# A change to a kernel

A Trainium2 kernel in raw Bass. Each change is traced through the code before it is run; then its result is given, and at the end why.

## The inputs

From the reference program:

~~~python
kernel_name = 'mk_gnn_preln_d4_gnn_r8_4d7754'
~~~

The reference program's inputs, by name, type and shape:

~~~text
x: float32 [12500, 64]
src: int32 [212500]
dst: int32 [212500]
edge_type_65: int32 [212500]
edge_weight: float32 [212500]
edge_weight1: float32 [212500, 1]
node_vec1: float32 [12500, 1]
L0_gnn_kernel: float32 [64, 64]
L0_gnn_bias: float32 [64]
L1_gnn_W: float32 [64, 64]
L1_gnn_b: float32 [64]
L1_gnn_w1: float32 [130, 64]
L1_gnn_b1: float32 [64]
L1_gnn_w2: float32 [64, 64]
L1_gnn_b2: float32 [64]
L1_gnn_w3: float32 [64, 1]
L1_gnn_b3: float32 [1]
L1_gnn_gamma: float32 [64]
L1_gnn_beta: float32 [64]
L2_gnn_W1: float32 [64, 64]
L2_gnn_a_src1: float32 [8, 8]
L2_gnn_a_dst1: float32 [8, 8]
L2_gnn_b1: float32 [64]
L2_gnn_W2: float32 [64, 64]
L2_gnn_a_src2: float32 [8, 8]
L2_gnn_a_dst2: float32 [8, 8]
L2_gnn_b2: float32 [64]
L2_gnn_W3: float32 [64, 64]
L2_gnn_a_src3: float32 [8, 8]
L2_gnn_a_dst3: float32 [8, 8]
L2_gnn_b3: float32 [64]
L3_gnn_W: float32 [2, 65, 64, 64]
L3_gnn_root: float32 [2, 64, 64]
L3_gnn_bias: float32 [2, 64]
L3_gnn_res_W: float32 [2, 64, 64]
L3_gnn_res_b: float32 [2, 64]
~~~

## The kernel

This version passes the check below. Parts that the changes do not touch are left out, as marked.

~~~python
from contextlib import ExitStack
import concourse.bass as bass
from concourse import mybir
F32, I32, BF16 = mybir.dt.float32, mybir.dt.int32, mybir.dt.bfloat16
ALU, ACT, AX = mybir.AluOpType, mybir.ActivationFunctionType, mybir.AxisListType
ENG = mybir.EngineType
ds = bass.ds
P = 128
N, E, D = 12500, 212500, 64
H = 8
R = 65
RT = R + 2
K = 8
CE = K * P
ET = 1664
EB = ET // P
EP = ET * P
CHUNKS = ET // K
NT = 100
NR = NT * P
G = 4
NB = 98
BT = 1768
BCHUNKS = BT // K
RW = 72
NW = 8
KA = 5
CLEARS = 48
ZERO = BT * RW // CLEARS
# ... lines 30 to 39 left out
class Chain:
    def __init__(self, eng, sem, base=0):
        self.eng, self.sem, self.base, self.n = eng, sem, base, 0
    def __call__(self, ins):
        self.n += 1
        ins.then_inc(self.sem, 1)
        self.eng.wait_ge(self.sem, self.base + self.n)
# ... lines 47 to 65 left out
def skewed(eng, first, second, count=CHUNKS):
    first(0, 0, 0)
    last = (count - 1) // 2
    with eng.Fori(0, last) as i:
        first(i * 2 + 1, 1, i)
        second(i * 2, 0, i)
        first(i * 2 + 2, 0, i + 1)
        second(i * 2 + 1, 1, i)
    if count % 2 == 0:
        first(count - 1, 1, last)
# ... lines 76 to 79 left out
def rounds(eng, steps, count=CHUNKS):
    def turn(t, i, q):
        for step, lead in steps:
            if not isinstance(t, int) or 0 <= t + lead < count:
                step(t + lead, (q + lead) % 4, i + (q + lead) // 4)
    for t in range(-max(lead for _, lead in steps), 0):
        turn(t, t // 4, t % 4)
    full = (count - max(lead for _, lead in steps)) // 4
    with eng.Fori(0, full) as i:
        for q in range(4):
            turn(i * 4 + q, i, q)
    for t in range(4 * full, count):
        turn(t, t // 4, t % 4)
def bases(nc, engine, base, c, first=0, count=K, top=N, per=K):
    _, regs = nc.values_load_multi_w_load_instructions(
        base[0:1, ds(c * per + first, count)], engines=(engine,), min_val=0, max_val=top,
# ... lines 96 to 101 left out
class Phase:
# ... lines 103 to 112 left out
    def sem(self, name):
        self.used.append(self.nc.alloc_semaphore(f"{self.name}_{name}"))
        return self.used[-1]
    def sems(self, names):
        return [self.sem(n) for n in names.split()]
    def sb(self, name, shape, dt=F32):
        return self.stack.enter_context(self.nc.sbuf_tensor(f"{self.name}_{name}", shape, dt))
    def ps(self, name, shape, dt=F32):
        return self.stack.enter_context(self.nc.psum_tensor(f"{self.name}_{name}", shape, dt))
def floor_by(chain, v, out, x, n):
# ... lines 123 to 136 stand in the diff
        rel16, in16 = (g.node[:, :, :].rearrange("p t d -> p (t d)")[:, n * EB * P // 2:(n + 1) * EB * P // 2].bitcast(
            BF16).rearrange("p (g e) -> p g e", e=P) for n in range(2))
        first_tile = ph.sb("first_tile", [P, EB, 1])
        dstf = g.sort[:, DST, :]
        turn = [ph.ps(f"turn{n}", [P, 512]) for n in range(4)]
        src_r, dst_r, prev_r, next_r, type_r = range(5)
        flat = EP - E
        with nc.Block() as block:
            @block.gpsimd
            def _(pool):
                nc.gpsimd.iota(g.iota[:, :], [[1, P]], base=0, channel_multiplier=0,
                               allow_small_or_imprecise_dtypes=True).then_inc(const, 1)
                nc.gpsimd.iota(g.lane[:, 0:1], [[0, 1]], base=0, channel_multiplier=1,
                               allow_small_or_imprecise_dtypes=True).then_inc(const, 1)
                nc.gpsimd.memset(g.ident[:, :], 0.0).then_inc(const, 1)
                nc.gpsimd.memset(g.upper[:, :], 1.0).then_inc(const, 1)
                nc.gpsimd.memset(g.heads[:, :], 1.0).then_inc(const, 1)
                pool.wait_ge(const, 5)
                nc.gpsimd.affine_select(out=g.ident[:, :], in_=g.ident[:, :], compare_op=ALU.not_equal,
                                        fill=1.0, base=0, pattern=[[-1, P]], channel_multiplier=1).then_inc(const, 1)
                nc.gpsimd.affine_select(out=g.upper[:, :], in_=g.upper[:, :], compare_op=ALU.is_gt,
                                        fill=0.0, base=0, pattern=[[1, P]], channel_multiplier=-1).then_inc(const, 1)
                hv = g.heads[:, 0:D].rearrange("p (h c) -> p h c", h=H)
                nc.gpsimd.affine_select(out=hv, in_=hv, compare_op=ALU.is_equal, fill=0.0, base=0,
                                        pattern=[[-1, H], [0, D // H]], channel_multiplier=1).then_inc(const, 1)
                iv = g.heads[:, D:D + 2 * H].rearrange("p (a h) -> p a h", a=2)
                nc.gpsimd.affine_select(out=iv, in_=iv, compare_op=ALU.is_equal, fill=0.0, base=0,
                                        pattern=[[0, 2], [-1, H]], channel_multiplier=1).then_inc(const, 1)
                pool.wait_ge(const, 9)
# ... lines 166 to 171 stand in the diff
                             (g.ew_p, g.ew), (g.ew1_p, g.ew1.rearrange("e o -> (e o)"))):
                    sp.dma_start(d[16:16 + E].rearrange("(a b) -> a b", a=20), a.rearrange("(a b) -> a b", a=20)
                                 ).then_inc(loaded, 16)
                sp.wait_ge(padded, 5)
                for d, p in ((g.src_p, 0), (g.dst_p, 0), (g.type_p, 1)):
                    sp.dma_start(d[16 + E:16 + EP].rearrange("(a b) -> a b", b=4), padi[0:flat // 4, 4 * p:4 * p + 4]
                                 ).then_inc(loaded, 16)
                for d in (g.ew_p, g.ew1_p):
                    sp.dma_start(d[16 + E:16 + EP].rearrange("(a b) -> a b", b=4), padf[0:flat // 4, 0:4]
                                 ).then_inc(loaded, 16)
                for at in (0, 16 + EP):
                    sp.dma_start(g.dst_p[at:at + 16].rearrange("(a b) -> a b", a=4), padi[0:4, 8:12]).then_inc(loaded, 16)
                sp.wait_ge(loaded, 12 * 16)
                for n, (d, off) in enumerate(((g.src_p, 16), (g.dst_p, 16), (g.dst_p, 15), (g.dst_p, 17),
# ... lines 186 to 203 stand in the diff
                nc.vector.memset(padi[:, 0:4], N).then_inc(padded, 1)
# ... lines 205 to 210 stand in the diff
                dve.wait_ge(rows_in, 7 * 16)
                for n in range(5):
                    chain(nc.vector.tensor_copy(rows[n][:, :, :], raw[n][:, :, :]))
                chain(nc.vector.tensor_tensor(rel16[:, :, :], rows[dst_r][:], rows[dst_r][:, :, 0:1].broadcast_to([P, EB, P]),
                                              ALU.subtract))
                chain(nc.vector.tensor_tensor(begins[:, :, :], rows[dst_r][:], rows[prev_r][:], ALU.not_equal))
                chain(nc.vector.tensor_tensor(rows[next_r][:], rows[dst_r][:], rows[next_r][:], ALU.not_equal))
                chain(nc.vector.tensor_scalar(mask[:, 1], rows[next_r][:], -BIG, None, ALU.mult))
                floor_by(chain, nc.vector, first_tile[:, :, :], rows[dst_r][:, :, 0:1], P)
                chain(nc.vector.tensor_scalar(first_tile[:, :, :], first_tile[:, :, :], float(P), None, ALU.mult))
                chain(nc.vector.tensor_tensor(in16[:, :, :], rows[dst_r][:], first_tile[:, :, :].broadcast_to([P, EB, P]),
                                              ALU.subtract))
                nc.vector.tensor_scalar(mask[:, 0], begins[:, :, :], -BIG, None, ALU.mult).then_inc(stored, 1)
                bank = 0
                for t, field in ((g.edges, SRC), (g.sort, DST), (g.edges, TYPE), (g.sort, EW), (g.sort, EW1),
                                 (g.edges, END)):
                    for b in range(0, EB, 4):
                        w = min(4, EB - b) * P
                        o = t[:, field, b * P:b * P + w]
                        dve.wait_ge(turned, bank + 1)
                        nc.vector.tensor_copy(o, turn[bank % 2][:, 0:w]).then_inc(copied, 1)
                        bank += 1
                dve.wait_ge(copied, bank)
                nc.vector.tensor_copy(g.base[0:1, :], dstf[0:1, :]).then_inc(copied, 1)
                for n, o in enumerate(range(0, ET, 512)):
                    w = min(512, ET - o)
                    dve.wait_ge(turned, bank + 1 + n)
                    nc.vector.tensor_tensor(g.edges[:, REL, o:o + w], dstf[:, o:o + w], turn[2 + n % 2][:, 0:w],
                                            ALU.subtract).then_inc(copied, 1)
                dve.wait_ge(copied, bank + 5)
# ... lines 241 to 244 left out
            def _(pe):
                pe.wait_ge(const, 9)
                pe.wait_ge(step, 8)
                bank = 0
                for src in (rows[src_r], rows[dst_r], rows[type_r], raw[5], raw[6], rows[next_r]):
                    for b in range(0, EB, 4):
                        if bank >= 2:
                            pe.wait_ge(copied, bank - 1)
                        for k in range(b, min(b + 4, EB)):
# ... lines 254 to 257 left out
                pe.wait_ge(copied, bank)
                pe.wait_ge(padded, 1)
                for n, o in enumerate(range(0, ET, 512)):
                    w = min(512, ET - o)
                    if n >= 2:
                        pe.wait_ge(copied, bank + 1 + n - 1)
                    nc.tensor.matmul(turn[2 + n % 2][:, 0:w], g.ones[0:1, :], dstf[0:1, o:o + w], start=True,
                                     stop=True).then_inc(turned, 1)
def power(nc, g, act, asked, given, n, data):
    act.wait_ge(asked, n)
    nc.scalar.activation(g.root[:, 0, :], data, ACT.Ln).then_inc(given, 1)
    act.wait_ge(given, 2 * n - 1)
    nc.scalar.activation(g.root[:, 0, :], g.root[:, 0, :], ACT.Exp, scale=-0.5).then_inc(given, 1)
def ask_power(nc, g, dve, chain, asked, given, n, data, exponent):
    dve.sem_inc(asked, 1)
    dve.wait_ge(given, 2 * n)
# ... lines 274 to 282 left out
def layernorm_relu(nc, g, dve, chain, x, h, sq, stat, asked, given, n=1):
# ... lines 284 to 287 left out
    chain(v.tensor_tensor(sq[:, :, :], h, h, ALU.mult))
    chain(v.tensor_reduce(stat[:, 1, :], sq[:, :, :], AX.X, ALU.add))
    chain(v.tensor_scalar(stat[:, 1, :], stat[:, 1, :], 1.0 / D, 1e-5, ALU.mult, ALU.add))
    ask_power(nc, g, dve, chain, asked, given, n, stat[:, 1, :], -0.5)
    chain(v.tensor_tensor(h, h, spread(stat[:, 1, :], D), ALU.mult))
    chain(v.tensor_scalar(h, h, 0.0, None, ALU.max))
def nodes_view(t, cols=slice(0, D)):
# ... lines 295 to 316 stand in the diff
            def _(act):
                power(nc, g, act, asked, given, 1, stat[:, 1, :])
def project(nc, g, name, weights, stores, first=None, dots=None, split=None, split_cols=slice(D + H, D + 2 * H),
            keep=None):
    cols = len(weights) * D
    extra = 2 * H if dots else 0
    groups = NT // G
    with Phase(nc, name) as ph:
        (w_in, staged, turned, turned_c, hidden, hidden_c, made, made_c, dotted) = ph.sems(
            "w_in staged turned turned_c hidden hidden_c made made_c dotted")
        step, mark, mark_a = ph.sems("step mark mark_a")
        put = [ph.sem(f"put{s}") for s in range(2)]
        puts = len(stores) + (split is not None)
        wide = split_cols.stop - split_cols.start
        parts, rest = ph.sb("parts", [P, 2, G, 3, wide], BF16), ph.sb("rest", [P, G, wide])
# ... lines 332 to 342 left out
        loads = sum(m is not None for m in weights) + (2 if first else 0) + (2 if dots else 0)
        with nc.Block() as block:
            @block.sync
            def _(sp):
# ... lines 347 to 350 left out
                if first:
                    sp.dma_start(w1[:, :], first[0]).then_inc(w_in, 16)
                    sp.dma_start(b1[:, :], first[1].unsqueeze(1)).then_inc(w_in, 16)
# ... lines 354 to 387 left out
            def _(dve):
# ... lines 389 to 392 left out
                def head(t, s, i):
                    dve.wait_ge(turned, ready(t))
                    dve.wait_ge(hidden if first else made, free2(t))
                    nc.vector.tensor_copy(ft[:, s, :], psf[s][:, :]).then_inc(turned_c, 1)
                def tail(t, s, i):
# ... lines 398 to 408 left out
                    if splits:
# ... lines 410 to 416 left out
                        chain(nc.vector.tensor_copy(p2, rest[:, :, :]))
# ... lines 418 to 420 left out
            def _(pe):
# ... lines 422 to 430 left out
                def tail(t, s, i):
# ... lines 432 to 434 left out
                    if first:
# ... lines 436 to 452 left out
def prime(eng, ph, g, sems):
    spot = ph.sb("prime", [1, len(sems), 16])
    for n, sem in enumerate(sems):
        eng.dma_start(spot[0:1, n, :], g.w["L0_gnn_bias"][16 * n:16 * n + 16].unsqueeze(0)).then_inc(sem, 16)
def bucket_places(nc, g):
    with Phase(nc, "hist") as ph:
        split, counted, kept, mark_a = ph.sems("split counted kept mark_a")
        step, asked, told, turned, taken, numbered, stored = ph.sems("step asked told turned taken numbered stored")
# ... lines 461 to 463 left out
        hi, first = ph.sb("hi", [1, BT]), ph.sb("first", [1, BCHUNKS])
        tile_no, begun = ph.sb("tile_no", [NB, BT]), ph.sb("begun", [NB, BT], BF16)
        place, rest = ph.sb("place", [P, EB, NB]), ph.sb("rest", [P, EB, NB])
        parts = ph.sb("parts", [P, 3, EB, NB], BF16)
        ps_n = [ph.ps(f"n{s}", [P, 512]) for s in range(2)]
        ps_h = [ph.ps(f"h{s}", [P, 512]) for s in range(2)]
        ps_t = [ph.ps(f"t{s}", [P, 512]) for s in range(4)]
        pieces = [(n, o, min(512, BT - o)) for n, o in enumerate(range(0, BT, 512))]
        groups = [(n, 4 * n, min(4, EB - 4 * n)) for n in range((EB + 3) // 4)]
        with nc.Block() as block:
            @block.gpsimd
# ... lines 475 to 480 stand in the diff
                def body(c, s, i):
                    dve.wait_ge(counted, free2(c))
                    nc.vector.tensor_tensor(one[:, s], repeat(g.iota[:, 0:NB], K),
                                            spread(g.sort[:, HI, ds(c * K, K)], NB), ALU.is_equal).then_inc(split, 1)
                pairs(dve, body)
            @block.tensor
            def _(pe):
                pe.sem_inc(counted, START)
                def body(c, s, i):
                    pe.wait_ge(split, ready(c))
                    pe.wait_ge(kept, free2(c))
                    for k in range(K):
                        last = nc.tensor.matmul(ps_n[s][0:NB, k:k + 1], one[:, s, k, :], g.ones16[:, 0:1], start=True,
                                                stop=True)
                    last.then_inc(counted, 1)
                pairs(pe, body)
            @block.scalar
            def _(act):
                act.sem_inc(kept, START)
                def body(c, s, i):
                    act.wait_ge(counted, ready(c))
                    alone(act, mark_a)
                    nc.scalar.activation(cnt[:, ds(c * K, K)], ps_n[s][0:NB, 0:K], ACT.Copy).then_inc(kept, 1)
                pairs(act, body)
        with nc.Block() as block:
            @block.vector
            def _(dve):
                v = nc.vector
                chain = Chain(dve, step)
# ... lines 510 to 514 left out
                dve.sem_inc(asked, 1)
# ... lines 516 to 522 left out
                dve.sem_inc(asked, 1)
# ... lines 524 to 527 left out
                chain(v.tensor_tensor(rest[:, :, :], place[:, :, :], parts[:, 0], ALU.subtract))
                chain(v.tensor_copy(parts[:, 1], rest[:, :, :]))
                chain(v.tensor_tensor(rest[:, :, :], rest[:, :, :], parts[:, 1], ALU.subtract))
                chain(v.tensor_copy(parts[:, 2], rest[:, :, :]))
# ... lines 532 to 542 left out
            def _(pe):
                pe.wait_ge(asked, 1)
                nc.tensor.matmul(ps_n[0][0:NB, 0:1], g.upper[0:NB, 0:NB], col[:, 0:1], start=True, stop=True).then_inc(told, 1)
                pe.wait_ge(asked, 2)
# ... lines 547 to 557 left out
            def _(sp):
                sp.wait_ge(taken, 1)
                for a in range(3):
                    sp.dma_start(g.place_rows[a, :].rearrange("(j p b) -> p j b", p=P, b=NB), parts[:, a]).then_inc(stored, 16)
                sp.wait_ge(stored, 48)
def edges_ordered(nc, g):
    with Phase(nc, "order") as ph:
        (turned, looked, weighed, filled, members, counted, count_c, split, ranked, placed) = ph.sems(
            "turned looked weighed filled members counted count_c split ranked placed")
        step_c, step_p, opened, cleared, inverted, kept, mark_a = ph.sems(
            "step_c step_p opened cleared inverted kept mark_a")
        rel_in, win, landed = ([ph.sem(f"{n}{q}") for q in range(4)] for n in ("rel_in", "win", "landed"))
# ... lines 570 to 592 left out
        with nc.Block() as block:
# ... lines 594 to 600 left out
                    sp.dma_start(place[:, s, :], g.place_rows[:, ds(c * (K * NB), K * NB)]).then_inc(win[q], 16)
                    for k, b in enumerate(bases(nc, ENG.SP, g.base, c)):
                        sp.dma_start(table[:, s, k, :], g.gcn_table16[ds(b, P), :]).then_inc(win[q], 16)
                rounds(sp, [(load, 0)])
                sp.dma_start(g.edges_kept, g.edges[:, :, :].rearrange("p f t -> p (f t)")).then_inc(kept, 16)
                sp.dma_start(g.base_kept, g.base[:, :]).then_inc(kept, 16)
                sp.wait_ge(kept, 32)
# ... lines 608 to 614 stand in the diff
                    pool.sem_inc(opened, 1)
                    for k in range(K):
                        nc.gpsimd.indirect_dma_start(g.bucket[:, :],
                                                     bass.IndirectOffsetOnAxis(ap=index[:, q, k:k + 1], axis=0),
                                                     rec[:, q, k, :], None).then_inc(landed[q], 16)
                rounds(pool, [(send, 0)])
# ... lines 621 to 623 left out
            def _(act):
                for q in (weighed, filled):
                    act.sem_inc(q, START)
                act.wait_ge(cleared, 3)
# ... lines 628 to 642 left out
            def _(dve):
# ... lines 644 to 646 left out
                v.memset(counts[:, :], 0.0).then_inc(cleared, 1)
                v.memset(rec[:, :, :, :], 0.0).then_inc(cleared, 1)
                v.tensor_copy(iota, g.iota[:, :]).then_inc(cleared, 1)
                dve.wait_ge(cleared, 3)
# ... lines 651 to 669 left out
                def add(k):
                    def step(c, q, i):
# ... lines 672 to 759 left out
            def _(dve):
                chain = Chain(dve, inverted)
                chain(nc.vector.tensor_scalar(g.node[:, :, 0:R], g.node[:, :, 0:R], 1.0, None, ALU.max))
                chain(nc.vector.reciprocal(g.node[:, :, 0:R], g.node[:, :, 0:R]))
            @block.sync
            def _(sp):
                sp.wait_ge(inverted, 2)
                sp.dma_start(nodes_view(g.inv_count, slice(0, R)), g.node[:, :, 0:R]).then_inc(kept, 16)
                sp.wait_ge(kept, 48)
def sum_gcn(nc, g):
    with Phase(nc, "gsum") as ph:
        members, apart, drawn, rest0, part2, summed, added, sorted_c, cleared, turned, copied, stored = ph.sems(
            "members apart drawn rest0 part2 summed added sorted_c cleared turned copied stored")
        mark_a, mark_p = ph.sems("mark_a mark_p")
        rec_in = [ph.sem(f"rec_in{q}") for q in range(4)]
# ... lines 775 to 777 left out
        rest, last_part = ph.sb("rest", [P, 2, K, D]), ph.sb("last_part", [P, 2, K, D], BF16)
# ... lines 779 to 781 left out
        rows = g.bucket.rearrange("(n p k) f -> n p (k f)", p=P, k=K)
# ... lines 783 to 788 left out
        with nc.Block() as block:
            @block.sync
            def _(sp):
                def load(c, q, i):
                    sp.wait_ge(summed, free4(c))
                    sp.wait_ge(sorted_c, free4(c))
                    sp.dma_start(rec[:, q].rearrange("p k f -> p (k f)"),
                                 rows[ds(c, 1), :, :].rearrange("o p f -> (o p) f")).then_inc(rec_in[q], 16)
                rounds(sp, [(load, 0)], BCHUNKS)
# ... lines 798 to 819 left out
            def _(dve):
# ... lines 821 to 823 left out
                v.memset(zeros[:, :], 0.0).then_inc(cleared, 1)
                v.memset(g.sums[:, :, :], 0.0).then_inc(cleared, 1)
                dve.wait_ge(cleared, 2)
# ... lines 827 to 848 left out
            def _(pe):
                pe.sem_inc(summed, START)
                pe.wait_ge(cleared, 1)
# ... lines 852 to 868 left out
        with nc.Block() as block:
            @block.tensor
            def _(pe):
                for n, o, w in tiles:
                    if n >= 2:
                        pe.wait_ge(copied, n - 1)
                    nc.tensor.transpose(ps_lo[n % 2][0:w, 0:P], g.sorted[:, 2, o:o + w], g.ident[:, :]).then_inc(turned, 1)
            @block.scalar
            def _(act):
                for n, o, w in tiles:
                    act.wait_ge(turned, n + 1)
                    nc.scalar.activation(lo16[0:w, n, :], ps_lo[n % 2][0:w, 0:P], ACT.Copy).then_inc(copied, 1)
            @block.sync
            def _(sp):
                full = BT // P
                sp.wait_ge(copied, len(tiles))
                sp.dma_start(g.lo_rows[0:full * P * P].rearrange("(n p e) -> p n e", p=P, e=P), lo16[:, 0:full, :]
                             ).then_inc(stored, 16)
                sp.dma_start(g.lo_rows[full * P * P:BT * P].rearrange("(p e) -> p e", e=P), lo16[0:BT - full * P, full, :]
                             ).then_inc(stored, 16)
                sp.wait_ge(stored, 32)
def after_gcn(nc, g):
    with Phase(nc, "gcn_end") as ph:
        loaded, step, stored, done, asked, given = ph.sems("loaded step stored done asked given")
        x, total, stat = ph.sb("x", [P, NT, D]), g.sums, ph.sb("stat", [P, 2, NT])
        bias = ph.sb("bias", [P, D])
        with nc.Block() as block:
            @block.sync
            def _(sp):
                sp.dma_start(x[:, :, :], nodes_view(g.xs)).then_inc(loaded, 16)
                sp.dma_start(bias[:, :], g.w["L0_gnn_bias"].partition_broadcast(P)).then_inc(loaded, 16)
                sp.wait_ge(done, 1)
                sp.dma_start(nodes_view(g.xs), x[:, :, :]).then_inc(stored, 16)
                sp.wait_ge(stored, 16)
            @block.vector
            def _(dve):
                chain = Chain(dve, step)
                dve.wait_ge(loaded, 32)
                chain(nc.vector.tensor_tensor(total[:, :, :], total[:, :, :], repeat(bias[:, :], NT), ALU.add))
                chain(nc.vector.tensor_scalar(total[:, :, :], total[:, :, :], 0.0, None, ALU.max))
                chain(nc.vector.tensor_tensor(x[:, :, :], x[:, :, :], total[:, :, :], ALU.add))
                dve.sem_inc(done, 1)
                layernorm_relu(nc, g, dve, chain, x, g.node[:, :, 0:D], total, stat, asked, given)
            @block.scalar
            def _(act):
                power(nc, g, act, asked, given, 1, stat[:, 1, :])
# ... lines 915 to 918 left out
def hyperbolic_in(nc, g):
    with Phase(nc, "log") as ph:
        step, ready_x, stored, asked, given, logs = ph.sems("step ready_x stored asked given logs")
        sq, rest, stat = ph.sb("sq", [P, NT, D]), g.sums, ph.sb("stat", [P, 5, NT])
        x = g.node
        d, t, q, yn = (stat[:, n, :] for n in range(4))
        with nc.Block() as block:
            @block.sync
            def _(sp):
                sp.wait_ge(ready_x, 1)
                sp.dma_start(nodes_view(g.hyp_dst), sq[:, :, :]).then_inc(stored, 16)
                sp.wait_ge(stored, 16)
            @block.scalar
            def _(act):
                power(nc, g, act, asked, given, 1, q)
                act.wait_ge(ready_x, 2)
                nc.scalar.activation(d, t, ACT.Ln, bias=1.0).then_inc(logs, 1)
                power(nc, g, act, asked, given, 2, yn)
# ... lines 937 to 965 left out
def edges_hyperbolic(nc, g):
    w = g.w
    with Phase(nc, "hyp") as ph:
        (staged, gather_at, turned, looked, squared, rooted, argued, geo, joined, h_kept, flat, flat_c, members) = ph.sems(
# ... lines 970 to 988 left out
        part, rest = ph.sb("part", [P, 2, K, D]), ph.sb("rest", [P, 2, K, D])
# ... lines 990 to 1006 left out
        with nc.Block() as block:
# ... lines 1008 to 1025 left out
            def _(pool):
                def gather(c, q, i):
                    pool.wait_ge(joined, free4(c))
                    pool.wait_ge(h_kept, free4(c))
                    pool.wait_ge(gather_at, ready(c))
                    pool.sem_inc(opened, 1)
                    for k in range(K):
                        nc.gpsimd.indirect_dma_start(
                            from_dst[:, q, k, :], None, g.hyp_dst[:, :],
                            bass.IndirectOffsetOnAxis(ap=src_at[:, q, k:k + 1], axis=0)).then_inc(got[q], 16)
                rounds(pool, [(gather, 0)], BCHUNKS)
# ... lines 1037 to 1092 left out
            def _(dve):
# ... lines 1094 to 1181 left out
                def first_rest(c, q, i):
                    dve.wait_ge(weighted, ready(c))
                    whole = flat_of(part[:, q % 2])
                    v.tensor_tensor(flat_of(rest[:, q % 2]), whole, upper(whole), ALU.subtract).then_inc(rest0, 1)
                def third_part(c, q, i):
                    dve.wait_ge(rest0, ready(c))
                    whole = flat_of(rest[:, q % 2])
                    v.tensor_tensor(flat_of(last_part[:, q % 2]), whole, upper(whole), ALU.subtract).then_inc(part2, 1)
                def pair_d1(c, q, i):
                    dve.wait_ge(geo, ready(c))
                    whole = pair[:, q, 0:2, :].rearrange("p a r -> p (a r)")
# ... lines 1193 to 1208 left out
            def _(pe):
# ... lines 1210 to 1215 left out
                def look(c, q, i):
# ... lines 1217 to 1220 left out
                    for k in range(K):
                        own = g.here[:, ds(regs[k], 1), :, :].rearrange("p o a d -> p (o a) d")
# ... lines 1223 to 1274 left out
def columns_to_nodes(nc, g, outer, sums, rows, ps):
    with Phase(nc, outer.name + "_turn") as ph:
        turned, copied = ph.sems("turned copied")
        with nc.Block() as block:
            @block.tensor
            def _(pe):
                for t in range(NT // G):
                    if t >= 2:
                        pe.wait_ge(copied, t - 1)
                    for j in range(G):
                        at = (t * G + j) * P
                        last = nc.tensor.transpose(ps[t % 2][:, j * rows:(j + 1) * rows], sums[0:rows, at:at + P],
                                                   g.ident[0:rows, 0:rows])
                    last.then_inc(turned, 1)
            @block.vector
            def _(dve):
                for t in range(NT // G):
                    dve.wait_ge(turned, t + 1)
                    nc.vector.tensor_copy(g.node[:, t * G:(t + 1) * G, 0:rows],
                                          ps[t % 2][:, 0:G * rows].rearrange("p (j r) -> p j r", j=G)).then_inc(copied, 1)
def after_hyperbolic(nc, g):
    with Phase(nc, "hyp_end") as ph:
        loaded, step, stored, done, asked, given, acted = ph.sems("loaded step stored done asked given acted")
        x, y, stat = ph.sb("x", [P, NT, D]), g.sums, ph.sb("stat", [P, 4, NT])
# ... lines 1299 to 1304 left out
            def _(sp):
                sp.dma_start(x[:, :, :], nodes_view(g.xs)).then_inc(loaded, 16)
                sp.dma_start(h, nodes_view(g.hyp_dst, slice(2 * D, 3 * D))).then_inc(loaded, 16)
                sp.dma_start(gamma[:, :], g.w["L1_gnn_gamma"].partition_broadcast(P)).then_inc(loaded, 16)
                sp.dma_start(beta[:, :], g.w["L1_gnn_beta"].partition_broadcast(P)).then_inc(loaded, 16)
                sp.wait_ge(done, 4)
                sp.dma_start(nodes_view(g.xs), x[:, :, :]).then_inc(stored, 16)
                sp.wait_ge(stored, 16)
            @block.scalar
            def _(act):
                power(nc, g, act, asked, given, 1, stat[:, 1, :])
                power(nc, g, act, asked, given, 2, stat[:, 2, :])
                act.wait_ge(done, 2)
                nc.scalar.activation(stat[:, 3, :], stat[:, 2, :], ACT.Tanh, scale=0.5).then_inc(acted, 1)
                act.wait_ge(done, 3)
                nc.scalar.activation(y[:, :, :], y[:, :, :], ACT.Silu).then_inc(acted, 1)
                power(nc, g, act, asked, given, 3, stat[:, 1, :])
# ... lines 1322 to 1361 left out
def edges_attention(nc, g, name):
    with Phase(nc, name) as ph:
# ... lines 1364 to 1367 left out
        step_a, step_b, step_c, opened, cleared, mark_a, mark_p, far_off, far = ph.sems(
# ... lines 1369 to 1371 left out
        rows = D + 2 * H
# ... lines 1373 to 1393 left out
        with nc.Block() as block:
# ... lines 1395 to 1410 left out
            def _(pool):
                def gather(c, q, i):
                    pool.wait_ge(filled, free4(c))
                    pool.wait_ge(gather_at, ready(c))
                    pool.sem_inc(opened, 1)
                    for k in range(K):
                        nc.gpsimd.indirect_dma_start(
                            from_src[:, q, k, :], None, g.gat_src[:, :],
                            bass.IndirectOffsetOnAxis(ap=src_at[:, q, k:k + 1], axis=0)).then_inc(got[q], 16)
                rounds(pool, [(gather, 0)])
# ... lines 1421 to 1468 left out
            def _(dve):
# ... lines 1470 to 1535 left out
                def add(k):
                    def step(c, q, i):
# ... lines 1538 to 1554 left out
            def _(pe):
# ... lines 1556 to 1558 left out
                def read_dst(c, q, i):
# ... lines 1560 to 1564 left out
                    for k in range(K):
                        own = g.gat_here[:, ds(regs[k], 2), :, :]
# ... lines 1567 to 1587 left out
                def product(h):
                    def step(c, q, i):
# ... lines 1590 to 1600 left out
def after_attention(nc, g, name, bias, last):
    with Phase(nc, name) as ph:
        loaded, step, stored, done, asked, given, exps = ph.sems("loaded step stored done asked given exps")
        tab, ad = ph.sb("tab", [P, NT, D + H]), ph.sb("ad", [P, NT, H])
        top, own = ph.sb("top", [P, NT, H]), ph.sb("own", [P, NT, H])
        bv, stat = ph.sb("bv", [P, D]), ph.sb("stat", [P, 2, NT])
# ... lines 1607 to 1612 left out
        with nc.Block() as block:
            @block.sync
            def _(sp):
                sp.dma_start(tab[:, :, :], nodes_view(g.gat_src, slice(0, D + H))).then_inc(loaded, 16)
                sp.dma_start(ad[:, :, :], nodes_view(g.gat_dst, slice(0, H))).then_inc(loaded, 16)
                sp.dma_start(bv[:, :], bias.partition_broadcast(P)).then_inc(loaded, 16)
                if last:
                    sp.dma_start(x[:, :, :], nodes_view(g.xs)).then_inc(loaded, 16)
                    sp.wait_ge(done, 1)
                    sp.dma_start(nodes_view(g.xs), x[:, :, :]).then_inc(stored, 16)
                    sp.wait_ge(stored, 16)
            @block.scalar
            def _(act):
                act.wait_ge(exps, 1)
                nc.scalar.activation(top[:, :, :], top[:, :, :], ACT.Exp).then_inc(exps, 1)
                nc.scalar.activation(own[:, :, :], own[:, :, :], ACT.Exp).then_inc(exps, 1)
                if last:
                    power(nc, g, act, asked, given, 1, stat[:, 1, :])
            @block.vector
            def _(dve):
                v = nc.vector
                chain = Chain(dve, step)
                dve.wait_ge(loaded, 16 * (4 if last else 3))
# ... lines 1636 to 1658 left out
def typed_tables(nc, g, name, weights, root, res_w):
    with Phase(nc, name) as ph:
        w_in, staged, turned, turned_c, made, even, odd, mark_a = ph.sems(
            "w_in staged turned turned_c made even odd mark_a")
        put = [ph.sem(f"put{s}") for s in range(2)]
# ... lines 1664 to 1669 left out
        rows = g.typed.rearrange("(n r) d -> n (r d)", r=RT)
        n_even, n_odd = 5, 4
        def copied(q, t):
# ... lines 1673 to 1680 left out
        with nc.Block() as block:
            @block.sync
            def _(sp):
# ... lines 1684 to 1689 left out
                def store(t, s, i):
                    for q in (8, 7):
                        sem, value = copied(q, t)
                        sp.wait_ge(sem, value)
                    sp.dma_start(rows[ds(t * P, P), :], res[:, s, :]).then_inc(put[s], 16)
                pairs(sp, store, NT)
                for s in range(2):
                    sp.wait_ge(put[s], 16 * (NT // 2) + 16)
            @block.scalar
            def _(act):
                act.sem_inc(staged, START)
                act.sem_inc(even, n_even)
                def stage_twice(t, p, i):
                    s = p % 2
                    act.wait_ge(turned, free2(t))
                    alone(act, mark_a)
                    nc.scalar.activation(stage[:, s], g.node[:, ds(t, 1), 0:D].broadcast_to([P, 2, D]), ACT.Copy
                                         ).then_inc(staged, 1)
                def out(t, p, i):
                    copy_out(act, lambda o, a: nc.scalar.activation(o, a, ACT.Copy), 0, t, p, i)
                rounds(act, [(stage_twice, 3), (out, 0)], NT)
            @block.vector
            def _(dve):
                v = nc.vector
                dve.sem_inc(turned_c, START)
                dve.sem_inc(odd, n_odd)
                def keep(t, p, i):
                    dve.wait_ge(turned, ready(t))
                    if not isinstance(t, int) or t >= 4:
                        dve.wait_ge(made, (t - 1) * len(groups))
                    v.tensor_copy(ft[:, p, :], psf[p % 2][:, 0:P]).then_inc(turned_c, 1)
                def out(t, p, i):
                    copy_out(dve, v.tensor_copy, 1, t, p, i)
                rounds(dve, [(keep, 2), (out, 0)], NT)
            @block.tensor
            def _(pe):
# ... lines 1726 to 1734 left out
                def products(t, p, i):
                    pe.wait_ge(turned_c, ready(t))
                    for q, r, m, half, o in groups:
                        sem, value = copied(q - 6, t) if q >= 6 else copied(q + 6 if q < 3 else q, t - 1)
                        pe.wait_ge(sem, value)
# ... lines 1740 to 1743 left out
def edges_relational(nc, g, name, first):
    with Phase(nc, name) as ph:
        (staged, gather_at, members, turned, turned_c, inverse, chosen, filled, summed, added) = ph.sems(
            "staged gather_at members turned turned_c inverse chosen filled summed added")
        step_a, step_b, opened, cleared, mark_a = ph.sems("step_a step_b opened cleared mark_a")
        win, got = ([ph.sem(f"{n}{q}") for q in range(4)] for n in ("win", "got"))
# ... lines 1750 to 1764 left out
        with nc.Block() as block:
            if first:
                @block.sync
                def _(sp):
                    def load(c, q, i):
                        sp.wait_ge(inverse, free2(c))
                        for k, b in enumerate(bases(nc, ENG.SP, g.base, c)):
                            sp.dma_start(table[:, q % 2, k, :], g.inv_count[ds(b, P), :]).then_inc(win[q], 16)
                    rounds(sp, [(load, 0)])
            @block.gpsimd
            def _(pool):
                def gather(c, q, i):
                    pool.wait_ge(filled, free4(c))
                    pool.wait_ge(gather_at, ready(c))
                    pool.sem_inc(opened, 1)
                    for k in range(K):
                        nc.gpsimd.indirect_dma_start(
                            from_src[:, q, k, :], None, g.typed[:, :],
                            bass.IndirectOffsetOnAxis(ap=src_at[:, q, k:k + 1], axis=0)).then_inc(got[q], 16)
                rounds(pool, [(gather, 0)])
# ... lines 1785 to 1805 left out
            def _(dve):
# ... lines 1807 to 1812 left out
                v.memset(sums[:, :], 0.0).then_inc(cleared, 1)
                v.tensor_copy(iota, g.iota[:, :]).then_inc(cleared, 1)
                dve.wait_ge(cleared, 2)
# ... lines 1816 to 1845 left out
                def add(k):
                    def step(c, q, i):
# ... lines 1848 to 1864 left out
            def _(pe):
# ... lines 1866 to 1882 left out
                def product(h):
                    def step(c, q, i):
# ... lines 1885 to 1901 left out
        def _(dve):
            nc.vector.scalar_tensor_tensor(g.typed_at[:, SIDX, :], g.edges[:, SRC, :], float(RT), g.edges[:, TYPE, :],
                                           ALU.mult, ALU.add)
def after_relational(nc, g, name, bias, res_bias, last):
    with Phase(nc, name) as ph:
        loaded, step, stored, done = ph.sems("loaded step stored done")
        own = ph.sb("own", [P, NT, 2 * D])
# ... lines 1909 to 1911 left out
        full, rest = N // P, N % P
        with nc.Block() as block:
            @block.sync
            def _(sp):
                sp.dma_start(own[:, :, :], nodes_view(g.typed.rearrange("(n r) d -> n (r d)", r=RT), slice(R * D, RT * D))
                             ).then_inc(loaded, 16)
                sp.dma_start(bv[:, 0, :], bias.partition_broadcast(P)).then_inc(loaded, 16)
                sp.dma_start(bv[:, 1, :], res_bias.partition_broadcast(P)).then_inc(loaded, 16)
                if last:
                    sp.dma_start(x[:, :, :], nodes_view(g.xs)).then_inc(loaded, 16)
                    sp.wait_ge(done, 1)
                    sp.dma_start(g.out[0:full * P, :].rearrange("(t p) d -> p t d", p=P), x[:, 0:full, :]
                                 ).then_inc(stored, 16)
                    sp.dma_start(g.out[full * P:N, :], x[0:rest, full, :]).then_inc(stored, 16)
                    sp.wait_ge(stored, 32)
            @block.vector
            def _(dve):
                v = nc.vector
                chain = Chain(dve, step)
                dve.wait_ge(loaded, 16 * (4 if last else 3))
                chain(v.tensor_tensor(h, h, own[:, :, 0:D], ALU.add))
                chain(v.tensor_tensor(h, h, repeat(bv[:, 0, :], NT), ALU.add))
                chain(v.tensor_scalar(h, h, 0.0, None, ALU.max))
                chain(v.tensor_tensor(own[:, :, D:2 * D], own[:, :, D:2 * D], repeat(bv[:, 1, :], NT), ALU.add))
                chain(v.tensor_scalar(own[:, :, D:2 * D], own[:, :, D:2 * D], 0.0, None, ALU.max))
                chain(v.tensor_tensor(h, h, own[:, :, D:2 * D], ALU.add))
# ... lines 1938 to 1942 left out
def gnn_kernel(nc, w, out, upto=99):
# ... lines 1944 to 1955 left out
    g.bucket = dram("bucket", (BT * P, RW))
# ... lines 1957 to 1963 left out
    with Phase(nc, "all") as ph:
        g.node = ph.sb("node", [P, NT, D + 2 * H])
# ... lines 1966 to 1968 left out
        g.iota, g.ident, g.upper = (ph.sb(n, [P, P]) for n in ("iota", "ident", "upper"))
        g.ident16, g.upper16, g.ones16, g.iota16 = (ph.sb(n, [P, P], BF16) for n in ("ident16", "upper16", "ones16", "iota16"))
        g.root = ph.sb("root", [P, 2, NT])
        g.lane = ph.sb("lane", [P, 1])
        g.ones = ph.sb("ones", [1, P])
        g.heads = ph.sb("heads", [H, D + 2 * H])
# ... lines 1975 to 1983 stand in the diff
            edges_ordered(nc, g)
        with Phase(nc, "by_src") as own:
            g.sorted, g.sums = own.sb("sorted", [P, 3, BT]), own.sb("sums", [P, NT, D])
            g.here = own.sb("here", [P, NT, 3, 2 * D], BF16)
            sum_gcn(nc, g)
            after_gcn(nc, g)
            hyperbolic_in(nc, g)
            project(nc, g, "hyp_in", [w["L1_gnn_w1"][0:D, :], w["L1_gnn_w1"][D:2 * D, :], None],
                    [(g.hyp_dst, slice(D, 3 * D), slice(D, 3 * D))],
                    first=(w["L1_gnn_W"], w["L1_gnn_b"]), keep=g.here[:, :, :, D:2 * D], split_cols=slice(0, D))
            edges_hyperbolic(nc, g)
            after_hyperbolic(nc, g)
        with Phase(nc, "again") as own:
            g.edges, g.base = own.sb("edges", [P, FIELDS, ET]), own.sb("base", [1, ET], I32)
            again = own.sem("again")
            g.gat_here = own.sb("gat_here", [P, NT, 3, H], BF16)
            g.base_tile, tile_row = own.sb("base_tile", [1, ET], I32), own.sb("tile_row", [1, 2, ET])
            tiled = own.sem("tiled")
            with nc.Block() as block:
                @block.sync
                def _(sp):
                    sp.dma_start(g.edges[:, :, :].rearrange("p f t -> p (f t)"), g.edges_kept).then_inc(again, 16)
                    sp.dma_start(g.base[:, :], g.base_kept).then_inc(again, 16)
                    sp.wait_ge(again, 32)
                @block.vector
                def _(dve):
                    dve.wait_ge(again, 32)
                    chain = Chain(dve, tiled)
                    chain(nc.vector.tensor_copy(tile_row[:, 0, :], g.base[:, :]))
                    floor_by(chain, nc.vector, tile_row[:, 1, :], tile_row[:, 0, :], P)
                    chain(nc.vector.tensor_copy(g.base_tile[:, :], tile_row[:, 1, :]))
# ... lines 2015 to 2020 left out
            g.typed_at = own.sb("typed_at", [P, 2, ET])
# ... lines 2022 to 2043 left out
~~~

## The check

Each version is built for the chip and then run in the instruction-level simulator with its race detector on. The run must end, and the outputs must be finite and agree with the reference within bounds. A version can fail by a data race, a semaphore race, a deadlock, NaN or inf, wrong values, a read of memory that it has not written, or a refusal by the build. The simulator fills memory that was never written with NaN and refuses most reads of bytes that still belong to an earlier tile.

## Change 1, to the kernel above

~~~diff
--- before.py
+++ after.py
@@ -123,14 +123,20 @@
     chain(v.tensor_scalar(out, x, 1.0 / n, -(n - 1) / (2.0 * n), ALU.mult, ALU.add))
     chain(v.tensor_scalar(out, out, MAGIC, None, ALU.add))
     chain(v.tensor_scalar(out, out, MAGIC, None, ALU.subtract))
+def clear_buckets(nc, g, pool, first, last):
+    rows = g.bucket.rearrange("(p w) f -> p (w f)", p=P)
+    for n in range(first, last):
+        if n >= 2:
+            pool.wait_ge(g.zeroed[n % 2], 16 * (n // 2))
+        nc.gpsimd.dma_start(rows[:, n * ZERO:(n + 1) * ZERO], g.zero[:, :]).then_inc(g.zeroed[n % 2], 16)
 def prepare(nc, g):
     with Phase(nc, "prep") as ph:
-        loaded, padded, const, turned, copied, step, stored, rows_in = ph.sems(
-            "loaded padded const turned copied step stored rows_in")
+        loaded, padded, const, turned, copied, step, stored, rows_in, x_in = ph.sems(
+            "loaded padded const turned copied step stored rows_in x_in")
         padi = ph.sb("padi", [P, 16], I32)
         padf = ph.sb("padf", [P, 16])
         raw = [ph.sb(f"raw{n}", [P, EB, P], I32 if n < 5 else F32) for n in range(7)]
-        rows = [ph.sb(f"rows{n}", [P, EB, P]) for n in range(5)]
+        rows = [raw[n][:, :, :].bitcast(F32) for n in range(5)]
         begins = g.node[:, :, :].rearrange("p t d -> p (t d)")[:, EB * P:2 * EB * P].rearrange("p (g e) -> p g e", e=P)
         mask = g.node[:, :, :].rearrange("p t d -> p (t d)")[:, 2 * EB * P:3 * EB * P].bitcast(BF16).rearrange(
             "p (n g e) -> p n g e", n=2, e=P)
@@ -166,6 +172,10 @@
                 nc.gpsimd.tensor_copy(g.ident16[:, :], g.ident[:, :])
                 nc.gpsimd.tensor_copy(g.upper16[:, :], g.upper[:, :])
                 nc.gpsimd.tensor_copy(g.iota16[:, :], g.iota[:, :])
+                pool.wait_ge(padded, 7)
+                pool.wait_ge(rows_in, 7 * 16)
+                pool.wait_ge(x_in, 32)
+                clear_buckets(nc, g, pool, 0, 8)
             @block.sync
             def _(sp):
                 for d, a in ((g.src_p, g.src), (g.dst_p, g.dst), (g.type_p, g.etype),
@@ -186,18 +196,16 @@
                                               (g.type_p, 16), (g.ew_p, 16), (g.ew1_p, 16))):
                     sp.dma_start(raw[n][:, :, :], d[off:off + EP].rearrange("(g p e) -> p g e", p=P, e=P)
                                  ).then_inc(rows_in, 16)
+                sp.wait_ge(padded, 7)
+                full, rest = N // P, N % P
+                sp.dma_start(g.x_all[:, 0:full, :], g.x[0:full * P, :].rearrange("(t p) d -> p t d", p=P)).then_inc(x_in, 16)
+                sp.dma_start(g.x_all[0:rest, full, :], g.x[full * P:N, :]).then_inc(x_in, 16)
                 sp.wait_ge(stored, 1)
                 for n, m in enumerate((g.first_mask, g.last_mask)):
                     sp.dma_start(m[0:EP].rearrange("(g p e) -> p g e", p=P, e=P), mask[:, n, :, :]).then_inc(loaded, 16)
                 sp.dma_start(g.rel_rows[0:EP].rearrange("(g p e) -> p g e", p=P, e=P), rel16[:, :, :]).then_inc(loaded, 16)
                 sp.dma_start(g.in_rows[0:EP].rearrange("(g p e) -> p g e", p=P, e=P), in16[:, :, :]).then_inc(loaded, 16)
                 sp.wait_ge(loaded, 16 * 16)
-            @block.scalar
-            def _(act):
-                act.wait_ge(padded, 6)
-                flat = g.bucket.rearrange("(p w) f -> p (w f)", p=P)
-                for n in range(CLEARS):
-                    act.dma_start(flat[:, n * ZERO:(n + 1) * ZERO], g.zero[:, :]).then_inc(g.zeroed, 16)
             @block.vector
             def _(dve):
                 nc.vector.memset(g.ones[:, :], 1.0).then_inc(padded, 1)
@@ -205,6 +213,7 @@
                 nc.vector.memset(padi[:, 4:8], 0).then_inc(padded, 1)
                 nc.vector.memset(padi[:, 8:12], -1).then_inc(padded, 1)
                 nc.vector.memset(padf[:, :], 0.0).then_inc(padded, 1)
+                nc.vector.memset(g.x_all[:, N // P:NT, :], 0.0).then_inc(padded, 1)
                 nc.vector.memset(g.zero[:, :], 0.0).then_inc(padded, 1)
                 nc.vector.memset(g.ones16[:, :], 1.0)
                 chain = Chain(dve, step)
@@ -295,22 +304,18 @@
     return t[0:NR, cols].rearrange("(t p) d -> p t d", p=P)
 def begin(nc, g):
     with Phase(nc, "begin") as ph:
-        loaded, step, cleared, stored, asked, given = ph.sems("loaded step cleared stored asked given")
-        x, sq, stat = ph.sb("x", [P, NT, D]), ph.sb("sq", [P, NT, D]), ph.sb("stat", [P, 2, NT])
-        full, rest = N // P, N % P
+        step, stored, asked, given = ph.sems("step stored asked given")
+        x, sq, stat = g.x_all, ph.sb("sq", [P, NT, D]), ph.sb("stat", [P, 2, NT])
         with nc.Block() as block:
+            @block.gpsimd
+            def _(pool):
+                clear_buckets(nc, g, pool, 8, 18)
             @block.sync
             def _(sp):
-                sp.wait_ge(cleared, 1)
-                sp.dma_start(x[:, 0:full, :], g.x[0:full * P, :].rearrange("(t p) d -> p t d", p=P)).then_inc(loaded, 16)
-                sp.dma_start(x[0:rest, full, :], g.x[full * P:N, :]).then_inc(loaded, 16)
-                sp.wait_ge(loaded, 32)
                 sp.dma_start(nodes_view(g.xs), x[:, :, :]).then_inc(stored, 16)
                 sp.wait_ge(stored, 16)
             @block.vector
             def _(dve):
-                nc.vector.memset(x[:, full:NT, :], 0.0).then_inc(cleared, 1)
-                dve.wait_ge(loaded, 32)
                 chain = Chain(dve, step)
                 layernorm_relu(nc, g, dve, chain, x, g.node[:, :, 0:D], sq, stat, asked, given)
             @block.scalar
@@ -475,6 +480,7 @@
             def _(pool):
                 nc.gpsimd.iota(tile_no[:, :], [[1, BT]], base=0, channel_multiplier=0,
                                allow_small_or_imprecise_dtypes=True).then_inc(numbered, 1)
+                clear_buckets(nc, g, pool, 18, CLEARS)
             @block.vector
             def _(dve):
                 dve.sem_inc(split, START)
@@ -608,7 +614,8 @@
             @block.gpsimd
             def _(pool):
                 prime(pool, ph, g, landed)
-                pool.wait_ge(g.zeroed, 16 * CLEARS)
+                for s in range(2):
+                    pool.wait_ge(g.zeroed[s], 16 * (CLEARS // 2))
                 def send(c, q, i):
                     pool.wait_ge(filled, ready(c))
                     pool.wait_ge(placed, ready(c))
@@ -1975,9 +1982,11 @@
         with Phase(nc, "by_dst") as own:
             g.edges, g.sort = own.sb("edges", [P, FIELDS, ET]), own.sb("sort", [P, SORTS, ET])
             g.base = own.sb("base", [1, ET], I32)
-            g.zero, g.zeroed = own.sb("zero", [P, ZERO]), own.sem("zeroed")
-            prepare(nc, g)
-            begin(nc, g)
+            g.zero, g.zeroed = own.sb("zero", [P, ZERO]), own.sems("zeroed0 zeroed1")
+            with Phase(nc, "whole") as whole:
+                g.x_all = whole.sb("x_all", [P, NT, D])
+                prepare(nc, g)
+                begin(nc, g)
             project(nc, g, "gcn_in", [w["L0_gnn_kernel"]], [(g.gcn_table, slice(0, D), slice(0, D))],
                     split=g.gcn_table16, split_cols=slice(0, D))
             bucket_places(nc, g)
~~~

### Trace

1. The diff, hunk by hunk.
- `clear_buckets` is new: DMAs on the Pool queue from `g.zero` into `g.bucket`, alternating between `g.zeroed[0]` and `g.zeroed[1]`.
- `prepare`: semaphore `x_in` is added; `rows[n]` becomes an F32 view of `raw[n]` for n 0 to 4.
- Pool in `prepare`: three waits, then clears 0 to 7.
- SP in `prepare`: a wait on `padded`, then two loads into `g.x_all`.
- The scalar block with 48 clears goes.
- DVE: a memset of `g.x_all[:, 97:100]` stands before the memset of `g.zero`.
- `begin`: its load, memset and waits go; `x = g.x_all`; Pool issues clears 8 to 17.
- `bucket_places`: Pool issues clears 18 to 47 after its iota.
- `edges_ordered`: one wait becomes two.
- Top level: two `zeroed` semaphores, and a nested phase "whole" holding `x_all`.

2. The count on `padded`. DVE increments for `ones` (1), `padi[:, 0:4]` (2), `padi[:, 4:8]` (3), `padi[:, 8:12]` (4), `padf` (5), `x_all` (6), `zero` (7). Seven is the total, so `pool.wait_ge(padded, 7)` can be met and covers `g.zero`. SP's older `wait_ge(padded, 5)` still means all of `padi` and `padf`, because the new memset comes after them; the Trainium skill's page on PSUM calls the VectorE queue strict FIFO. PE's wait for 1 still means `g.ones`.

3. Can the loads of `x_all` collide with its memset? N // P = 97 and N % P = 84. The memset writes columns 97, 98 and 99 on all partitions. The first load writes columns 0 to 96; the second writes partitions 0 to 83 of column 97, which overlaps. `sp.wait_ge(padded, 7)` precedes both loads, and the memset is increment 6. The two loads are disjoint from each other. Partitions 84 to 127 of column 97 stay zero, so all of [128, 100, 64] is written.

4. Who sees the loads end? `x_in` gets 16 + 16, and Pool waits for 32, the full total, before its clears. SP itself never waits for it. In `begin`, SP stores `x_all` and DVE reads it with no semaphore wait. Both follow the end of the `prepare` block, which Pool reaches only after x_in = 32. That blocks join all engines is only inferred here, from `gsum`. In `gsum` the second block's PE reads `g.sorted` with no wait in that block on its producer, though waits in the first block may already cover it. The order therefore runs load, Pool, block end, reader. The old `loaded` and `cleared` waits went together with their increments, so no wait in `begin` is orphaned.

5. In-place conversion. `nc.vector.tensor_copy(rows[n][:, :, :], raw[n][:, :, :])` now reads int32 and writes fp32 at the same addresses. Both are 4 bytes, so element i lands exactly on element i. Would a two-port mode disturb this? The skill's VectorE page warns about partial overlaps, where port 1 writes elements that port 0 has yet to read. Here the shift is zero: the outermost dim is 13 on both sides, and each port writes only addresses it has already read. The wrong stretch dst[K/2−sh, K/2) measured there is empty for sh = 0.

6. Does anything need the integers after the conversion? The printed later readers are `rel16`, `begins`, `next_r`, `mask[:, 1]`, `first_tile` and `in16`, all through `rows`. PE's list takes `rows[src_r]`, `rows[dst_r]`, `rows[type_r]`, `raw[5]`, `raw[6]` and `rows[next_r]`; 5 and 6 are F32 and not converted. PE waits `step` 8: five copies, `rel16`, `begins`, `next_r` make 8, so all its sources are final. The body in lines 254 to 257 is left out. The DMAs into `raw` all finish before `dve.wait_ge(rows_in, 7 * 16)`. The views are sliced APs with the same shape [128, 13, 128] as the old tensors, and `rel16`, also an AP after bitcast, is indexed likewise.

7. The loop of `clear_buckets`. n = 0 and 1 issue without a wait. n = 2 waits zeroed0 ≥ 16, and only n = 0 has posted there. n = 3 waits zeroed1 ≥ 16. n = 7 waits zeroed1 ≥ 48, from 1, 3, 5. Each semaphore has at most one DMA in flight and each wait asks for everything issued on it. The skill's DMA page warns that two DMAs in flight on one semaphore can fill a count early; that cannot happen here.

8. Across the calls. In `begin`, n = 8 waits zeroed0 ≥ 64: clears 0, 2, 4, 6 give 64. n = 17 waits zeroed1 ≥ 128: 1, 3, ..., 15 give eight times 16. In `bucket_places`, n = 18 waits zeroed0 ≥ 144: 0 to 16 even, nine times 16. n = 47 waits zeroed1 ≥ 368, 23 times 16. The semaphores belong to "by_dst", which stays open through all of this, so the end of "prep", "begin" or "whole" has no printed claim on them. The final waits are 16 * 24 = 384 on each, exactly 24 clears each.

9. The clears' addresses. ZERO = 1768 * 72 / 48 = 2652; 48 * 2652 = 127296 = 1768 * 72, so all columns are covered and clears are disjoint. `g.zero` lives in "by_dst", so a clear still in flight when "prep" or "whole" closes reads bytes that are not reused. Its one writer is ordered by `padded` 7. Both ends are fp32, so no cast or transpose arises, and a plain copy is legal from Pool.

10. Does a scatter meet a clear? `edges_ordered` waits for both totals on Pool before `rounds(pool, [(send, 0)])`, the first printed access of `g.bucket` other than clears. `prime` writes only `spot`.

11. A deadlock through Pool's new waits? `padded` needs only DVE's opening memsets; `rows_in` and `x_in` need SP, which waits `loaded` 192 and `padded`, neither from a clear. SP's `stored` wait comes after the x loads, and DVE's route to it needs `rows_in`. The constants on `const` are signalled before Pool's new waits, so PE is not held. SP's last target is 12 + 2 + 2 = 16 DMAs on `loaded`. In `bucket_places` the iota precedes the clears, so `numbered` is not delayed.

12. Space and nesting. In `prepare`, 5 * 6656 = 33280 bytes per partition go and 25600 come: a net fall. `begin` keeps the same three shapes. "whole" closes before `project`. It has no semaphore of its own; "by_src" likewise opens only `sb` buffers in full view, so a phase without semaphores is a form that builds.

13. Weighing. Every changed count matches its increments, and no fault was met. The riskiest new access is the read of `g.x_all` in `begin` without a wait; `pool.wait_ge(x_in, 32)` before the block's end closes it. Next is the in-place conversion, closed by exact overlap at equal widths. What is left is the unseen phase and block code. The forecast is that the version passes.

Verdict before the run: it passes the check (chance of passing: 88 in 100).

### Result

The version passed the check. It also gave the right result on a Trainium2 chip.

## Why change 1 passed

A near version failed with a semaphore race:

~~~text
SemaphoreRace: Pool (I-74) waits for semaphore $100 by_dst_zeroed >= 16, which can be met by Pool (I-71) (incremented it to 16) and also by Pool (I-72) (incremented it to 32): on hardware the wait may pass after either.
~~~

From that version to this one:

~~~diff
--- before.py
+++ after.py
@@ -128,6 +128,6 @@
     for n in range(first, last):
         if n >= 2:
-            pool.wait_ge(g.zeroed, 16 * (n - 1))
-        nc.gpsimd.dma_start(rows[:, n * ZERO:(n + 1) * ZERO], g.zero[:, :]).then_inc(g.zeroed, 16)
+            pool.wait_ge(g.zeroed[n % 2], 16 * (n // 2))
+        nc.gpsimd.dma_start(rows[:, n * ZERO:(n + 1) * ZERO], g.zero[:, :]).then_inc(g.zeroed[n % 2], 16)
 def prepare(nc, g):
     with Phase(nc, "prep") as ph:
@@ -615,5 +615,6 @@
             def _(pool):
                 prime(pool, ph, g, landed)
-                pool.wait_ge(g.zeroed, 16 * CLEARS)
+                for s in range(2):
+                    pool.wait_ge(g.zeroed[s], 16 * (CLEARS // 2))
                 def send(c, q, i):
                     pool.wait_ge(filled, ready(c))
@@ -1982,5 +1983,5 @@
             g.edges, g.sort = own.sb("edges", [P, FIELDS, ET]), own.sb("sort", [P, SORTS, ET])
             g.base = own.sb("base", [1, ET], I32)
-            g.zero, g.zeroed = own.sb("zero", [P, ZERO]), own.sem("zeroed")
+            g.zero, g.zeroed = own.sb("zero", [P, ZERO]), own.sems("zeroed0 zeroed1")
             with Phase(nc, "whole") as whole:
                 g.x_all = whole.sb("x_all", [P, NT, D])
~~~

The easiest place to break is the wait inside `clear_buckets`, which throttles DMAs that are still in flight. Here clear n waits with `pool.wait_ge(g.zeroed[n % 2], 16 * (n // 2))`, and its target equals everything issued so far on that semaphore. Clear 2 waits for 16 on `zeroed0`, where only clear 0 has posted. Clear 47 waits for 368 on `zeroed1`, the sum of the 23 odd clears 1 to 45. One increment alone can complete each wait, although two clears may be in flight.

The near version put all clears on one `g.zeroed` and waited for `16 * (n - 1)`. Clear 2 then waited for 16 with clears 0 and 1 both out. The message names that wait, `by_dst_zeroed >= 16`, met by I-71 or I-72; these are likely clears 0 and 1. The rule is in the message, and the Trainium skill's DMA page agrees: two DMAs in flight on one semaphore can fill the count early, and the page's advice is one semaphore per in-flight slot.

The kernel before the change also used one semaphore, but its only wait was `pool.wait_ge(g.zeroed, 16 * CLEARS)`, the full total. The split version waits for 16 * 24 = 384 on each before the scatter, again the full totals.

The trace in hindsight. Step 7 decided it: at most one clear in flight per semaphore, and every wait asks for all that was issued on it. Step 8 carried the count over the three calls; 64, 128, 144, 368 and 384 all recount correctly. Step 13 ranked the unwaited read of `g.x_all` as riskiest, while the near version's fault lay in the clears' semaphores, which steps 7 and 8 had closed. Step 4 inferred from another phase that a block's end joins the engines, and steps 12 and 13 left the phase and block code unseen; the clean run settles those doubts for the check. Lines 254 to 257, left out in step 6, gave no fault in it either.

To carry over. When a stream of DMAs gains waits part-way, check that each increment issued so far on that semaphore is either counted in the wait's target or ordered after the increments it counts; if one is neither, give each slot its own semaphore.
